# First feed-forward pass: ternary weight preparation split per matrix, with start-up work reordered on the vector, tensor and GpSimd engines

A Trainium2 kernel in raw Bass, reviewed for correctness before it was run.

## The reference

~~~python
import numpy as np
import jax
import jax.numpy as jnp
def _softmax(x, axis=-1):
    return jax.nn.softmax(x, axis=axis)
def _gelu(x):
    return jax.nn.gelu(x, approximate=True)
def _silu(x):
    return jax.nn.silu(x)
def _sigmoid(x):
    return jax.nn.sigmoid(x)
def _layernorm(x, axis=-1, eps=1e-05):
    m = jnp.mean(x, axis=axis, keepdims=True)
    v = jnp.var(x, axis=axis, keepdims=True)
    return (x - m) / jnp.sqrt(v + eps)
def _scatter_add(tgt, idx, src, axis=0):
    return tgt.at[idx].add(src)
def _segment_sum(src, seg, n):
    return jax.ops.segment_sum(src, seg, n)
kernel_name = 'mk_macaron_d1_jaxref_r4_6227c6'
def setup_inputs(seed: int=0):
    np.random.seed(seed)
    _w = jnp.asarray
    def _L0_attn_setup():
        import jax, jax.numpy as jnp
        import numpy as np
        LAMBDA_0 = 1.0
        EPS = 1e-06
        key = jax.random.key(seed)
        ks = jax.random.split(key, 5)
        B, T, D, H = (4, 512, 256, 128)
        x = jax.random.normal(ks[0], (B, T, D), dtype=jnp.float32)
        Wq = jax.random.normal(ks[1], (H, D), dtype=jnp.float32) * D ** (-0.5)
        Wk = jax.random.normal(ks[2], (H, D), dtype=jnp.float32) * D ** (-0.5)
        Wv = jax.random.normal(ks[3], (H, D), dtype=jnp.float32) * D ** (-0.5)
        Wo = jax.random.normal(ks[4], (D, H), dtype=jnp.float32) * H ** (-0.5)
        bq = jnp.zeros((H,), jnp.float32)
        bk = jnp.zeros((H,), jnp.float32)
        bv = jnp.zeros((H,), jnp.float32)
        bo = jnp.zeros((D,), jnp.float32)
        return {'x': x, 'Wq': Wq, 'bq': bq, 'Wk': Wk, 'bk': bk, 'Wv': Wv, 'bv': bv, 'Wo': Wo, 'bo': bo}
    _L0_attn_in = _L0_attn_setup()
    def _L0_ffn_setup():
        import jax, jax.numpy as jnp
        import numpy as np
        EMB = 256
        FF = 4 * EMB
        def _ternary(w):
            scale = jnp.maximum(jnp.mean(jnp.abs(w)), 1e-08)
            w_t = jnp.clip(jnp.round(w / scale), -1.0, 1.0)
            return w + jax.lax.stop_gradient(w_t - w)
        key = jax.random.key(seed)
        kx, k1, k2, kb1, kb2 = jax.random.split(key, 5)
        x = jax.random.normal(kx, (4, 512, EMB), dtype=jnp.float32)
        lim1 = 1.0 / np.sqrt(EMB)
        lim2 = 1.0 / np.sqrt(FF)
        W1 = jax.random.uniform(k1, (FF, EMB), jnp.float32, -lim1, lim1)
        b1 = jax.random.uniform(kb1, (FF,), jnp.float32, -lim1, lim1)
        W2 = jax.random.uniform(k2, (EMB, FF), jnp.float32, -lim2, lim2)
        b2 = jax.random.uniform(kb2, (EMB,), jnp.float32, -lim2, lim2)
        return {'x': x, 'W1': W1, 'b1': b1, 'W2': W2, 'b2': b2}
    _L0_ffn_in = _L0_ffn_setup()
    _d = {'L0_attn_x': _L0_attn_in['x'], 'L0_attn_Wq': _L0_attn_in['Wq'], 'L0_attn_bq': _L0_attn_in['bq'], 'L0_attn_Wk': _L0_attn_in['Wk'], 'L0_attn_bk': _L0_attn_in['bk'], 'L0_attn_Wv': _L0_attn_in['Wv'], 'L0_attn_bv': _L0_attn_in['bv'], 'L0_attn_Wo': _L0_attn_in['Wo'], 'L0_attn_bo': _L0_attn_in['bo'], 'L0_ffn_W1': _L0_ffn_in['W1'], 'L0_ffn_b1': _L0_ffn_in['b1'], 'L0_ffn_W2': _L0_ffn_in['W2'], 'L0_ffn_b2': _L0_ffn_in['b2']}
    _x0 = _d['L0_attn_x']
    _d['L0_attn_x'] = jax.random.normal(jax.random.fold_in(jax.random.key(seed), 1), (8, 1024, 256), dtype=_x0.dtype)
    del _x0
    return _d
def reference(L0_attn_x, L0_attn_Wq, L0_attn_bq, L0_attn_Wk, L0_attn_bk, L0_attn_Wv, L0_attn_bv, L0_attn_Wo, L0_attn_bo, L0_ffn_W1, L0_ffn_b1, L0_ffn_W2, L0_ffn_b2):
    def _L0_attn_ref(x, Wq, bq, Wk, bk, Wv, bv, Wo, bo):
        import jax, jax.numpy as jnp
        import numpy as np
        LAMBDA_0 = 1.0
        EPS = 1e-06
        B, T, D = x.shape
        H = Wq.shape[0]
        Q = jnp.einsum('btd,hd->bth', x, Wq) + bq
        K = jnp.einsum('btd,hd->bth', x, Wk) + bk
        V = jnp.einsum('btd,hd->bth', x, Wv) + bv
        A0 = jnp.broadcast_to(jnp.eye(H, dtype=jnp.float32) / LAMBDA_0, (B, H, H))
        M0 = jnp.zeros((B, H, H), jnp.float32)
        def step(carry, qkv):
            A, M = carry
            q, k, v = qkv
            s_t = jnp.sum(k * q, axis=-1, keepdims=True)
            u = k / (jnp.linalg.norm(k, axis=-1, keepdims=True) + EPS)
            Au = jnp.einsum('bij,bj->bi', A, u)
            denom = 1.0 + jnp.sum(u * Au, axis=-1, keepdims=True)
            A = A - jnp.einsum('bi,bj->bij', Au, Au) / denom[..., None]
            z = Au / denom
            alpha = s_t * z
            M = M + jnp.einsum('bi,bj->bij', v, alpha)
            o = jnp.einsum('bij,bj->bi', M, q)
            return ((A, M), o)
        qkv = (jnp.swapaxes(Q, 0, 1), jnp.swapaxes(K, 0, 1), jnp.swapaxes(V, 0, 1))
        _, O = jax.lax.scan(step, (A0, M0), qkv)
        O = jnp.swapaxes(O, 0, 1)
        return jnp.einsum('bth,dh->btd', O, Wo) + bo
    def _L0_ffn_ref(x, W1, b1, W2, b2):
        import jax, jax.numpy as jnp
        import numpy as np
        EMB = 256
        FF = 4 * EMB
        def _ternary(w):
            scale = jnp.maximum(jnp.mean(jnp.abs(w)), 1e-08)
            w_t = jnp.clip(jnp.round(w / scale), -1.0, 1.0)
            return w + jax.lax.stop_gradient(w_t - w)
        h = jnp.einsum('bsd,fd->bsf', x, _ternary(W1)) + b1
        h = jax.nn.gelu(h, approximate=False)
        out = jnp.einsum('bsf,df->bsd', h, _ternary(W2)) + b2
        return out
    x = L0_attn_x
    x = x + 0.5 * _L0_ffn_ref(_layernorm(x, axis=-1), L0_ffn_W1, L0_ffn_b1, L0_ffn_W2, L0_ffn_b2)
    x = x + _L0_attn_ref(_layernorm(x, axis=-1), L0_attn_Wq, L0_attn_bq, L0_attn_Wk, L0_attn_bk, L0_attn_Wv, L0_attn_bv, L0_attn_Wo, L0_attn_bo)
    x = x + 0.5 * _L0_ffn_ref(_layernorm(x, axis=-1), L0_ffn_W1, L0_ffn_b1, L0_ffn_W2, L0_ffn_b2)
    return x
_drawn_inputs = setup_inputs
def setup_inputs(seed=0):
    import zlib
    import numpy as np
    out = dict(_drawn_inputs(seed))
    spreads = {'L0_attn_bq': (0.0, 0.1),
     'L0_attn_bk': (0.0, 0.1),
     'L0_attn_bv': (0.0, 0.1),
     'L0_attn_bo': (0.0, 2.0)}
    factors = {'L0_ffn_b1': 8.0, 'L0_ffn_b2': 200.0}
    for name, (base, spread) in spreads.items():
        noise = np.random.default_rng([zlib.crc32(name.encode()), seed]).standard_normal(out[name].shape)
        drawn = base * np.exp(spread * noise) if base else spread * noise
        out[name] = jnp.asarray(drawn.astype(out[name].dtype))
    for name, factor in factors.items():
        out[name] = (out[name] * factor).astype(out[name].dtype)
    return out
~~~

## The kernel before

This version passed the check below.

Parts that the change does not touch are left out, as marked.

~~~python
from contextlib import ExitStack
import concourse.bass as bass
from concourse import mybir
F32 = mybir.dt.float32
F16 = mybir.dt.float16
ALU = mybir.AluOpType
ACT = mybir.ActivationFunctionType
AX_X = mybir.AxisListType.X
P = 128
BATCH, T, D = 8, 1024, 256
H = 128
FF = 1024
DC = D // P
FC = FF // P
TOKENS = BATCH * T
BLOCK = 512
BT = BLOCK // P
NBLOCK = TOKENS // BLOCK
CHUNKS = T // P
NP = BATCH * CHUNKS
GROUP = 4
NG = NP // GROUP
HC = CHUNKS // 2
NSTEP = 2 * BATCH
LN_EPS = 1e-5
NORM_EPS = 1e-6
W = 32
RW = W // 2
NW = P // W
# ... lines 30 to 46 left out
def is_first(st):
    return isinstance(st.n, int) and st.n == 0
def is_last(st, count):
    return isinstance(st.n, int) and st.n == count - 1
def constants(nc, ctx, c):
    def sb(name, shape, dt=F32):
        return ctx.enter_context(nc.sbuf_tensor(name, shape, dt))
# ... lines 54 to 65 left out
class Preparation:
    def __init__(self, nc, ctx, a, c, ps):
        def tmp(name, shape, dt=F32):
            return ctx.enter_context(nc.sbuf_tensor(name, shape, dt))
        def sem(name):
            return ctx.enter_context(nc.semaphore(name))
# ... lines 72 to 75 left out
        self.part = tmp("partial_sums", [P, 2, 32])
        self.colsum = tmp("column_sums", [P, 2])
        self.mean_w = tmp("mean_weights", [P, P])
        self.thr = tmp("thresholds", [P, 2, 2])
        self.below = tmp("below", [P, 2, 2048])
        self.b2_rows = tmp("b2_rows", [P, D])
        self.ps = ps
        self.w_in = [sem("prep_w1_in"), sem("prep_w2_in")]
        self.small_in = sem("prep_small_in")
        self.abs_done = sem("prep_abs_done")
        self.dve = sem("prep_dve_chain")
        self.links = 0
        self.sums_done = sem("prep_sums_done")
        self.mean_done = sem("prep_mean_done")
        self.pool = sem("prep_pool_chain")
        self.consts_done = sem("prep_constants_done")
        self.hb2_done = sem("prep_half_b2_done")
        self.ready = [sem("prep_w1_ready"), sem("prep_w2_ready")]
    def load(self, sp, i):
        view = self.a["W2T" if i else "W1T"].rearrange("(c p) f -> p c f", p=P)
        sp.dma_start(self.raw[i][:].rearrange("p (c f) -> p c f", c=FC if i else DC), view
                     ).then_inc(self.w_in[i], 16)
    def load_small(self, sp):
        sp.dma_start(self.c.b1[:], self.a["b1"]).then_inc(self.small_in, 16)
        sp.dma_start(self.b2_rows[:], self.a["b2"].partition_broadcast(P)).then_inc(self.small_in, 16)
    def absolute(self, act):
        nc = self.nc
        for i in range(2):
            act.wait_ge(self.w_in[i], 16)
            for half in (slice(0, 1024), slice(1024, 2048)):
                nc.scalar.activation(self.absw[:, i, half], self.raw[i][:, half], ACT.Abs).then_inc(self.abs_done, 1)
        act.wait_ge(self.small_in, 32)
        nc.scalar.mul(self.c.hb2[:], self.b2_rows[:], 0.5).then_inc(self.hb2_done, 1)
    def link(self, v, ins):
        self.links += 1
        ins.then_inc(self.dve, 1)
        v.wait_ge(self.dve, self.links)
    def sums(self, v, i):
        nc = self.nc
        for h in range(2):
            v.wait_ge(self.abs_done, 2 * i + h + 1)
            ins = nc.vector.tensor_reduce(
                self.part[:, i, 16 * h:16 * h + 16],
                self.absw[:, i, 1024 * h:1024 * h + 1024].rearrange("p (a b) -> p a b", b=64), AX_X, ALU.add)
        self.link(v, ins)
        nc.vector.tensor_reduce(self.colsum[:, i:i + 1], self.part[:, i], AX_X, ALU.add).then_inc(self.sums_done, 1)
    def means(self, pe):
        pe.wait_ge(self.consts_done, 1)
        pe.wait_ge(self.sums_done, 2)
        self.nc.tensor.matmul(self.ps, self.mean_w[:], self.colsum[:], start=True, stop=True
                              ).then_inc(self.mean_done, 1)
    def thresholds(self, v):
        nc, thr = self.nc, self.thr
        v.wait_ge(self.mean_done, 1)
        self.link(v, nc.vector.tensor_scalar(thr[:, 0], self.ps, 1e-8, 0.5, ALU.max, ALU.mult))
        self.link(v, nc.vector.tensor_scalar(thr[:, 1], thr[:, 0], -1.0, None, ALU.mult))
    def ternary(self, v, i):
        nc, thr = self.nc, self.thr
        self.link(v, nc.vector.tensor_scalar(self.below[:, i], self.raw[i][:], thr[:, 1, i:i + 1], None, ALU.is_lt))
        nc.vector.scalar_tensor_tensor(out=self.tern[i], in0=self.raw[i][:], scalar=thr[:, 0, i:i + 1],
                                       in1=self.below[:, i], op0=ALU.is_gt, op1=ALU.subtract
                                       ).then_inc(self.ready[i], 1)
    def constants(self, pool):
        nc, c = self.nc, self.c
        nc.gpsimd.memset(c.minus_half[:], -0.5)
        nc.gpsimd.memset(c.eps[:], LN_EPS)
        nc.gpsimd.memset(c.plus_half[:], 0.5)
        nc.gpsimd.memset(self.mean_w[:], 1.0 / (FF * D))
        nc.gpsimd.memset(c.ident[:], 0.0)
        nc.gpsimd.memset(c.causal[:], 1.0).then_inc(self.pool, 1)
        pool.wait_ge(self.pool, 1)
        nc.gpsimd.affine_select(out=c.ident[:], in_=c.ident[:], compare_op=ALU.not_equal, fill=1.0,
                                base=0, pattern=[[1, P]], channel_multiplier=-1)
        nc.gpsimd.affine_select(out=c.causal[:], in_=c.causal[:], compare_op=ALU.is_ge, fill=0.0,
                                base=0, pattern=[[1, P]], channel_multiplier=-1).then_inc(self.pool, 1)
        pool.wait_ge(self.pool, 2)
        nc.gpsimd.tensor_copy(c.ident16[:], c.ident[:]).then_inc(self.consts_done, 1)
        pool.wait_ge(self.consts_done, 1)
    def leaf_constants(self, pool):
        nc, c = self.nc, self.c
# ... lines 156 to 164 left out
def feed_forward(nc, name, src, dst, c, a=None):
    x_v = src.rearrange("(n p t) d -> n p t d", p=P, t=BT)
    o_v = dst.rearrange("(n p t) d -> n p t d", p=P, t=BT)
    with ExitStack() as ctx:
        def sb(what, shape, dt=F32):
            return ctx.enter_context(nc.sbuf_tensor(f"{name}_{what}", shape, dt))
        def psum(what, shape, dt=F32):
            return ctx.enter_context(nc.psum_tensor(f"{name}_{what}", shape, dt))
        def sem(what):
            return ctx.enter_context(nc.semaphore(f"{name}_{what}"))
# ... lines 175 to 188 left out
        xo = [sb(f"x_out{s}", [P, BT, D]) for s in range(2)]
        ps_t = [psum(f"ps_t{i}", [P, DC, BLOCK], F16) for i in range(2)]
        ps_h = [psum(f"ps_h{i}", [P, BLOCK]) for i in range(4)]
        ps_y = [psum(f"ps_y{i}", [P, D]) for i in range(2)]
        x_in = [sem(f"x_in{s}") for s in range(2)]
        bn_done = sem("bn_done")
        stats_done = sem("stats_done")
        ve_done = sem("ve_done")
        rstd_done = sem("rstd_done")
        xn_done = sem("xn_done")
        xh_done = sem("xh_done")
        xl_done = sem("xl_done")
        xb_done = sem("xb_done")
        tr_done = sem("tr_done")
        xT_done = sem("xT_done")
        h_done = sem("h_done")
        g_done = sem("g_done")
        hl_done = sem("hl_done")
        y_done = sem("y_done")
        xo_done = sem("xo_done")
        stored = [sem(f"stored{s}") for s in range(2)]
        prep = Preparation(nc, ctx, a, c, ps_y[0][:, 0:2]) if a is not None else None
        def two_ahead(st):
            return not isinstance(st.n, int) or st.n + 2 < NBLOCK
        def run(eng, step):
            steps(eng, NBLOCK, step, tail=3)
        with nc.Block() as block:
            @block.sync
            def _(sp):
                def load(st):
                    if not (isinstance(st.n, int) and st.n < 2):
                        wait(sp, xn_done, st.n - 1)
                        wait(sp, xb_done, st.n - 1)
                    sp.dma_start(x[st.s][:], x_v[st.n]).then_inc(x_in[st.s], 16)
                def step(st):
                    if two_ahead(st):
                        load(st.later(2))
                load(Step(0, 0))
                if prep:
                    prep.load(sp, 0)
                    prep.load(sp, 1)
                    prep.load_small(sp)
                load(Step(0, 1))
                run(sp, step)
            @block.vector
            def _(v):
                def stats(st):
# ... lines 236 to 239 left out
                    v.wait_ge(bn_done, st.n + 1)
                    wait(v, rstd_done, st.n)
                    nc.vector.memset(gate[:], 0.0)
                    for t in range(BT):
                        i = nc.vector.bn_aggr(mv[:, t], bn[:, t])
                    i.then_inc(stats_done, 1)
                def normalise(st):
                    v.wait_ge(rstd_done, st.n + 1)
                    wait(v, xh_done, st.n)
                    wait(v, xl_done, st.n)
                    for t in range(BT):
                        i = nc.vector.tensor_scalar(xn[:, t], x[st.s][:, t], mv[:, t, 0:1], rstd[:, t:t + 1],
                                                    ALU.subtract, ALU.mult)
                    i.then_inc(xn_done, 1)
                def rest(st, f):
                    v.wait_ge(g_done, FC * st.n + f + 1)
                    if f == 0:
                        wait(v, y_done, BT * (st.n - 1)) if not is_first(st) else None
                    nc.vector.tensor_tensor(hl[st.s][:, f], ps_h[f % 4][:], hh[st.s][:, f],
                                            ALU.subtract).then_inc(hl_done, 1)
                def copy_xT(st):
                    v.wait_ge(tr_done, st.n + 1)
                    wait(v, h_done, FC * (st.n - 1)) if not is_first(st) else None
                    nc.vector.tensor_copy(xTh[st.s][:], ps_t[0][:]).then_inc(xT_done, 1)
                    nc.vector.tensor_copy(xTl[st.s][:], ps_t[1][:]).then_inc(xT_done, 1)
                def finish(st, t):
                    v.wait_ge(y_done, BT * st.n + t + 1)
                    if t == 0:
                        v.wait_ge(xb_done, st.n + 1)
                        wait(v, stored[st.s], st.pair * 16)
                    nc.vector.scalar_tensor_tensor(out=xo[st.s][:, t], in0=ps_y[t % 2][:], scalar=0.5,
                                                   in1=xb[st.s][:, t], op0=ALU.mult, op1=ALU.add
                                                   ).then_inc(xo_done, 1)
                def step(st):
                    first, last, prev = is_first(st), is_last(st, NBLOCK), st.later(-1)
                    if not last:
                        normalise(st.later(1))
                    for f in range(FC):
                        rest(st, f)
                        if not first and f in (2, 4, 6):
                            finish(prev, (f - 2) // 2)
                        if f == 5 and not last:
                            copy_xT(st.later(1))
                        if f == 6 and two_ahead(st):
                            stats(st.later(2))
                    if not first:
                        finish(prev, BT - 1)
                stats(Step(0, 0))
                if prep:
                    prep.sums(v, 0)
                normalise(Step(0, 0))
                if prep:
                    prep.sums(v, 1)
                stats(Step(0, 1))
                if prep:
                    prep.thresholds(v)
                    prep.ternary(v, 0)
                copy_xT(Step(0, 0))
                if prep:
                    prep.ternary(v, 1)
                run(v, step)
                for t in range(BT):
                    finish(Step((NBLOCK - 1) // 2, (NBLOCK - 1) % 2), t)
            @block.gpsimd
            def _(pool):
                def rsqrt(st):
                    pool.wait_ge(stats_done, st.n + 1)
                    nc.gpsimd.tensor_tensor(ve[:], mv[:, :, 1], c.eps[:], ALU.add).then_inc(ve_done, 1)
                    pool.wait_ge(ve_done, st.n + 1)
                    wait(pool, xn_done, st.n)
                    nc.gpsimd.tensor_tensor(rstd[:], ve[:], c.minus_half[:], ALU.pow).then_inc(rstd_done, 1)
                def split(st):
                    pool.wait_ge(xh_done, st.n + 1)
                    wait(pool, tr_done, st.n)
                    nc.gpsimd.tensor_tensor(xl[:], xn[:], xh[:], ALU.subtract).then_inc(xl_done, 1)
                def add_bias(st):
                    pool.wait_ge(x_in[st.s], 16 * (st.pair + 1))
                    wait(pool, xo_done, BT * (st.n - 1)) if not is_first(st) else None
                    nc.gpsimd.tensor_tensor(xb[st.s][:], x[st.s][:],
                                            c.hb2[:].unsqueeze(1).to_broadcast([P, BT, D]),
                                            ALU.add).then_inc(xb_done, 1)
                def step(st):
                    if not is_last(st, NBLOCK):
                        split(st.later(1))
                    add_bias(st)
                    if two_ahead(st):
                        rsqrt(st.later(2))
                if prep:
                    prep.constants(pool)
                rsqrt(Step(0, 0))
                if prep:
                    pool.wait_ge(rstd_done, 1)
                    prep.leaf_constants(pool)
                split(Step(0, 0))
                rsqrt(Step(0, 1))
                if prep:
                    pool.wait_ge(prep.hb2_done, 1)
                run(pool, step)
            @block.scalar
            def _(act):
                def high(st):
                    act.wait_ge(xn_done, st.n + 1)
                    wait(act, tr_done, st.n)
                    nc.scalar.activation(xh[:], xn[:], ACT.Copy).then_inc(xh_done, 1)
                def gelu(st, f):
                    act.wait_ge(h_done, FC * st.n + f + 1)
                    if f == 0:
                        wait(act, y_done, BT * (st.n - 1)) if not is_first(st) else None
                    nc.scalar.activation(hh[st.s][:, f], ps_h[f % 4][:], ACT.Gelu, bias=c.b1[:, f:f + 1])
                    nc.scalar.activation(ps_h[f % 4][:], ps_h[f % 4][:], ACT.Gelu,
                                         bias=c.b1[:, f:f + 1]).then_inc(g_done, 1)
                def store(st):
                    wait(act, xo_done, BT * (st.n + 1))
                    act.dma_start(o_v[st.n], xo[st.s][:]).then_inc(stored[st.s], 16)
                def step(st):
                    late = st.later(-2)
                    for f in range(FC):
                        gelu(st, f)
                        if f == 2 and not (isinstance(st.n, int) and st.n < 2):
                            store(late)
                        if f == 0 and not is_last(st, NBLOCK):
                            high(st.later(1))
                if prep:
                    prep.absolute(act)
                high(Step(0, 0))
                run(act, step)
# ... lines 366 to 370 left out
            def _(pe):
                def turn(st):
                    pe.wait_ge(xh_done, st.n + 1)
                    pe.wait_ge(xl_done, st.n + 1)
                    wait(pe, xT_done, 2 * st.n)
                    for i, part in enumerate((xh, xl)):
                        for d in range(DC):
                            for t in range(BT):
                                ins = nc.tensor.transpose(ps_t[i][:, d, t * P:(t + 1) * P],
                                                          part[:, t, d * P:(d + 1) * P], c.ident16[:])
                    ins.then_inc(tr_done, 1)
                def first_product(st, f):
                    if f == 0:
                        pe.wait_ge(xT_done, 2 * (st.n + 1))
                    if not (is_first(st) and f < 4):
                        pe.wait_ge(hl_done, FC * st.n + f - 3)
                    k = 0
                    for d in range(DC):
                        for part in (xTh, xTl):
                            ins = nc.tensor.matmul(ps_h[f % 4][:], c.w1[:, d, f * P:(f + 1) * P], part[st.s][:, d],
                                                   start=(k == 0), stop=(k == 2 * DC - 1))
                            k += 1
                    ins.then_inc(h_done, 1)
                def second_product(st, t, half):
                    if t == 0 and half == 0:
                        pe.wait_ge(hl_done, FC * (st.n + 1))
                    if half == 0 and not (is_first(st) and t < 2):
                        pe.wait_ge(xo_done, BT * st.n + t - 1)
                    for f in range(half * FC // 2, (half + 1) * FC // 2):
                        for part in (hh, hl):
                            ins = nc.tensor.matmul(ps_y[t % 2][:], part[st.s][:, f, t * P:(t + 1) * P], c.w2[:, f],
                                                   start=(f == 0 and part is hh), stop=(f == FC - 1 and part is hl))
                    if half:
                        ins.then_inc(y_done, 1)
                def step(st):
                    first, last, prev = is_first(st), is_last(st, NBLOCK), st.later(-1)
                    for f in range(FC):
                        first_product(st, f)
                        if not first and f > 0:
                            second_product(prev, (f - 1) // 2, (f - 1) % 2)
                        if f == 5 and not last:
                            turn(st.later(1))
                    if not first:
                        second_product(prev, BT - 1, 1)
                if prep:
                    prep.means(pe)
                turn(Step(0, 0))
                if prep:
                    pe.wait_ge(prep.ready[0], 1)
                    pe.wait_ge(prep.ready[1], 1)
                run(pe, step)
                for t in range(BT):
                    for half in range(2):
                        second_product(Step((NBLOCK - 1) // 2, (NBLOCK - 1) % 2), t, half)
def keys(nc, x1, m, c, a):
    x_v = x1.rearrange("(n c t) d -> n t c d", c=HC, t=P)
    uT_v = m.uT.rearrange("(c b) i j -> b i c j", b=BATCH)
    with ExitStack() as ctx:
        def sb(what, shape, dt=F32):
            return ctx.enter_context(nc.sbuf_tensor(f"keys_{what}", shape, dt))
        def psum(what, shape, dt=F32):
            return ctx.enter_context(nc.psum_tensor(f"keys_{what}", shape, dt))
        def sem(what):
            return ctx.enter_context(nc.semaphore(f"keys_{what}"))
        w = sb("wk", [P, DC, H])
        bias = sb("bk", [P, H])
        x = [sb(f"x{s}", [P, HC, D]) for s in range(2)]
        bn = sb("bn", [P, HC, 6])
        gate, no_sum = sb("gate", [P, 1]), sb("no_sum", [P, 1])
        mv = sb("mean_var", [P, HC, 2])
        ve = sb("var_eps", [P, HC])
# ... lines 442 to 461 left out
        ve_done = sem("ve_done")
        rstd_done = sem("rstd_done")
        xn_done = sem("xn_done")
        ta_done = sem("ta_done")
# ... lines 466 to 485 left out
        with nc.Block() as block:
            @block.sync
            def _(sp):
                def load(st):
                    if not (isinstance(st.n, int) and st.n < 2):
                        wait(sp, xn_done, st.n - 1)
                    sp.dma_start(x[st.s][:], x_v[st.n]).then_inc(x_in[st.s], 16)
# ... lines 493 to 512 left out
            def _(v):
# ... lines 514 to 518 left out
                def aggregate(st):
                    v.wait_ge(bn_done, st.n + 1)
                    wait(v, rstd_done, st.n)
                    nc.vector.memset(gate[:], 0.0)
                    for t in range(HC):
                        i = nc.vector.bn_aggr(mv[:, t], bn[:, t])
                    i.then_inc(stats_done, 1)
                def normalise(st):
                    v.wait_ge(rstd_done, st.n + 1)
                    wait(v, ta_done, st.n)
                    for t in range(HC):
                        i = nc.vector.tensor_scalar(xn[:, t], x[st.s][:, t], mv[:, t, 0:1], rstd[:, t:t + 1],
                                                    ALU.subtract, ALU.mult)
                    i.then_inc(xn_done, 1)
                def add_bias(st):
# ... lines 534 to 539 left out
                def add_eps(st):
                    v.wait_ge(norm_done, st.n + 1)
                    wait(v, rnorm_done, st.n)
                    nc.vector.tensor_scalar(norm_eps[:], norm[:], NORM_EPS, None, ALU.add)
                    nc.vector.tensor_scalar(m.knorm[:, bass.ds(st.n * HC, HC)], norm[:], NORM_EPS, None,
                                            ALU.add).then_inc(norm_eps_done, 1)
                def invert(st):
# ... lines 547 to 583 left out
            def _(pool):
                def rsqrt(st):
# ... lines 586 to 588 left out
                    wait(pool, xn_done, st.n)
                    nc.gpsimd.tensor_tensor(rstd[:], ve[:], c.minus_half[:], ALU.pow).then_inc(rstd_done, 1)
                def root(st):
                    pool.wait_ge(ksq_done, st.n + 1)
# ... lines 593 to 633 left out
            def _(pe):
# ... lines 635 to 655 left out
                def squares(st):
# ... lines 657 to 659 left out
                    for j in range(HC):
                        i = nc.tensor.matmul(ps_p[st.s][:, j], u[st.s][:, j], u[st.s][:, j], start=True, stop=True)
                    i.then_inc(p_done, 1)
                def step(st):
# ... lines 664 to 669 left out
LEAF_IN, LEAF_OUT, TURN_N, SCHUR, FIRST, ROWS, COLUMNS, QV, DOTS = (
    "leaf in", "leaf out", "turn n", "schur", "first", "rows", "columns", "qv", "dots")
def make_plan(end, with_qv):
    def qv(first, count):
        return [(QV, first, count), (DOTS, first, count)] if with_qv else []
    assert NSTEP == 16
    return [(LEAF_IN, 0, 32), *qv(0, 6), (LEAF_OUT, 0, 32), (SCHUR, 0, 32),
# ... lines 677 to 683 left out
QV_MAX = 6
BANKS = 4
# ... lines 686 to 705 left out
def y_fill(g):
    return max(2 * g - 1, 0)
def s_fill(g, count):
    return min(2 * g + 2, 2 * count - 1)
def factorise(nc, name, end, m, c, a=None):
    first_time = a is not None
    plan = make_plan(end, first_time)
    fills = Fills(plan)
    with ExitStack() as ctx:
        def sb(what, shape, dt=F32):
            return ctx.enter_context(nc.sbuf_tensor(f"{name}_{what}", shape, dt))
        def psum(what, shape, dt=F32):
            return ctx.enter_context(nc.psum_tensor(f"{name}_{what}", shape, dt))
        def sem(what):
            return ctx.enter_context(nc.semaphore(f"{name}_{what}"))
        KK, Tn, Tt, dinv, ndinv = m.KK, m.Tn, m.Tt, m.dinv, m.ndinv
        prod = sb("rank_one", [P, RW, W])
        mult = [sb(f"multipliers{i}", [P, W]) for i in range(2)]
        dl = sb("lane_dinv", [P, W])
        Y = [sb(f"Y{i}", [P, 512]) for i in range(2)]
# ... lines 726 to 737 left out
        YV = {w: sb(f"Yd_and_V{w}", [P, NP, w]) for w in (32, 64)}
        ps_lane = psum("ps_lane", [P, 2, 512])
        M = ps_lane[:].rearrange("p a (b x) -> p (a b) x", x=2 * W)
        ps = [psum(f"ps{i}", [P, 512]) for i in range(BANKS)]
        ps_q = psum("ps_q", [P, HC, P])
        ps_v = psum("ps_v", [P, HC, H])
# ... lines 744 to 772 left out
        with nc.Block() as block:
# ... lines 774 to 804 left out
            def _(pool):
# ... lines 806 to 813 left out
                def qv(index, n, slot):
# ... lines 815 to 821 left out
                    pool.wait_ge(u_in[s], 16 * (n // 2 + 1))
                    if slot == 0 and n:
                        pool.wait_ge(filled, fills.start[index])
                    nc.gpsimd.tensor_tensor(uq[:, slot], uT[s][:], qT[s][:], ALU.mult).then_inc(uq_done, 1)
                if first_time:
                    nc.gpsimd.memset(ones[:], 1.0).then_inc(ones_done, 1)
# ... lines 828 to 835 left out
            def _(v):
# ... lines 837 to 841 left out
                def leaf(index, o):
                    r = leaf_number(o)
                    R = c.R[r % 2]
                    def multipliers(j):
                        for h in range(2):
                            lanes = slice(h * NP, (h + 1) * NP)
                            shape = [NP, W - 1 - j]
                            i = nc.vector.scalar_tensor_tensor(
                                out=mult[j % 2][lanes, j + 1 - h:W - h], in0=R[lanes, j, j + 1:W], scalar=-1.0,
                                in1=dl[lanes, j:j + 1].to_broadcast(shape), op0=ALU.mult, op1=ALU.mult)
                        return note(i)
                    v.wait_ge(leaf_in, r + 1)
# ... lines 854 to 861 left out
                    for j in range(W - 1):
# ... lines 863 to 865 left out
                        for h in range(2):
                            lanes = slice(h * NP, (h + 1) * NP)
                            i = nc.vector.scalar_tensor_tensor(
                                out=R[lanes, j + 1, window], in0=R[lanes, j, window],
                                scalar=mult[j % 2][lanes, j + 1 - h:j + 2 - h],
                                in1=M[own:own + NP, (j + 1) // 2, window], op0=ALU.mult, op1=ALU.add)
                        i.then_inc(row_done, 1)
                        r0 = (j + 2) // 2
# ... lines 874 to 876 left out
                        if n:
                            v.wait_ge(chain, links[0])
                            i = nc.vector.tensor_tensor(prod[:, :n],
                                                        mult[j % 2][:, 2 * r0::2].unsqueeze(2).to_broadcast(shape),
                                                        R[:, j:j + 1, window].to_broadcast(shape), ALU.mult)
                            product = note(i)
                        v.wait_ge(row_done, W * r + j + 2)
# ... lines 884 to 897 left out
                def leaf_out(index, o):
                    n = fills.start[index] + 4
                    v.wait_ge(filled, n + 1)
                    nc.vector.tensor_copy(dinv[span(o, W)], ps[n % BANKS][0:W, 0:NP])
                    nc.vector.tensor_scalar(ndinv[span(o, W)], ps[n % BANKS][0:W, 0:NP], -1.0, None,
                                            ALU.mult).then_inc(dve_emptied, 1)
                def schur(index, o, w):
                    n, count = groups_of(w)
                    b1, b2 = span(o, w), span(o + w, w)
                    def scale(g):
                        pr = slice(g * n, g * n + n)
                        v.wait_ge(act_emptied, fills.emptied(fills.start[index] + y_fill(g) + 1, "act"))
                        nc.vector.tensor_tensor(YV[w][b1, pr], Y[g % 2][b1].rearrange("i (p j) -> i p j", p=n),
                                                ndinv[b1, pr].unsqueeze(2).to_broadcast([w, n, w]),
                                                ALU.mult).then_inc(yd_done, 1)
                    def update(g):
                        pr = slice(g * n, g * n + n)
                        fill = fills.start[index] + s_fill(g, count)
                        v.wait_ge(filled, fill + 1)
                        nc.vector.tensor_tensor(KK[b2, pr, b2],
                                                ps[fill % BANKS][b2].rearrange("i (p j) -> i p j", p=n),
                                                KK[b2, pr, b2], ALU.add).then_inc(dve_emptied, 1)
                    v.wait_ge(dve_emptied, fills.emptied(fills.start[index], "dve"))
# ... lines 921 to 933 left out
            def _(act):
# ... lines 935 to 939 left out
                def leaf_in_(fill):
                    empty(fill, M[NP:, :, 0:W], ps[fill % BANKS][0:NP].rearrange("p (r x) -> p r x", x=W))
                def leaf_out(first, o):
                    for q in range(4):
                        fill, at = first + q, o + 8 * q
                        empty(fill, Tt[span(o, W), :, at:at + 8],
                              ps[fill % BANKS][0:W].rearrange("j (i p) -> j p i", i=8))
                    if leaf_number(o) + 1 < NW:
                        act.wait_ge(leaf_done, leaf_number(o) + 1)
                        reset_lanes()
                def turn_n(first, o):
                    for q in range(4):
                        fill, at = first + q, o + 8 * q
                        empty(fill, Tn[span(o, W), :, at:at + 8],
                              ps[fill % BANKS][0:W].rearrange("i (j p) -> i p j", j=8))
                def schur(first, o, w):
                    for g in range(groups_of(w)[1]):
                        fill = first + y_fill(g)
                        empty(fill, Y[g % 2][span(o, w)], ps[fill % BANKS][span(o, w)])
                def qv(n):
                    s = n % 2
# ... lines 961 to 969 left out
                def block_out(first, w, at, dst):
                    n, count = groups_of(w)
                    for g in range(count):
                        fill = first + g
                        empty(fill, dst(slice(g * n, g * n + n)),
                              ps[fill % BANKS][at].rearrange("i (p j) -> i p j", p=n))
                reset_lanes()
                if first_time:
                    act.wait_ge(w_in, 64)
                for index, (kind, o, w) in enumerate(plan):
# ... lines 980 to 985 left out
                    elif kind == DOTS:
                        empty(first, m.uq[:, o * HC:(o + w) * HC], ps[first % BANKS][:, :w * HC])
                    elif kind == LEAF_OUT:
                        leaf_out(first, o)
# ... lines 990 to 1000 left out
            def _(pe):
                def free(fill):
                    last = fill - BANKS
                    if last >= 0:
                        user = fills.users[last]
                        pe.wait_ge(act_emptied if user == "act" else dve_emptied,
                                   fills.emptied(last + 1, user))
                    return ps[fill % BANKS]
# ... lines 1009 to 1011 left out
                def leaf_in_(first, o):
# ... lines 1013 to 1020 left out
                    i.then_inc(leaf_in, 1)
                def turn(fill, source, final=None):
                    to = free(fill)
                    for k in range(8):
# ... lines 1025 to 1122 left out
def gram(nc, m, c):
    uT_v, UA_v = (y.rearrange("(g k) i j -> g i k j", k=GROUP) for y in (m.uT, m.UA))
    with ExitStack() as ctx:
        def sb(what, shape, dt=F32):
            return ctx.enter_context(nc.sbuf_tensor(f"gram_{what}", shape, dt))
        def psum(what):
            return [ctx.enter_context(nc.psum_tensor(f"gram_{what}{i}", [P, GROUP, P], F32)) for i in range(2)]
        def sem(what):
            return ctx.enter_context(nc.semaphore(f"gram_{what}"))
# ... lines 1132 to 1141 left out
        with nc.Block() as block:
# ... lines 1143 to 1160 left out
            def _(v):
                def scale(st):
                    if not is_first(st):
                        wait(v, a_done, st.n - 1)
                    nc.vector.tensor_tensor(Td[st.s][:], m.Tn[:, bass.ds(st.n * GROUP, GROUP), :],
                                            m.dinv[:, bass.ds(st.n * GROUP, GROUP)].unsqueeze(2).to_broadcast(group),
                                            ALU.mult).then_inc(td_done, 1)
                def copy_w(st):
                    v.wait_ge(w_done, st.n + 1)
# ... lines 1170 to 1253 left out
def outputs(nc, x1, x2, m, c, a):
    x_v, o_v = (y.rearrange("(b c t) d -> c t b d", b=BATCH, t=P) for y in (x1, x2))
    UA_v, qT_v, v_v = (y.rearrange("(g k) i j -> g i k j", k=GROUP) for y in (m.UA, m.qT, m.v))
    with ExitStack() as ctx:
        def sb(what, shape, dt=F32):
            return ctx.enter_context(nc.sbuf_tensor(f"out_{what}", shape, dt))
        def psum(what, shape):
            return ctx.enter_context(nc.psum_tensor(f"out_{what}", shape, F32))
        def sem(what):
            return ctx.enter_context(nc.semaphore(f"out_{what}"))
# ... lines 1264 to 1283 left out
        with nc.Block() as block:
# ... lines 1285 to 1306 left out
            def _(pool):
                def scale_v(st):
# ... lines 1309 to 1312 left out
                    nc.gpsimd.tensor_tensor(vd[st.s][:], v0[st.s][:], dcol[st.s][:].unsqueeze(2).to_broadcast(group),
                                            ALU.mult).then_inc(vd_done, 1)
                def add_bias(st):
                    pool.wait_ge(x_in[st.s], 16 * (st.pair + 1))
# ... lines 1317 to 1328 left out
            def _(v):
# ... lines 1330 to 1334 left out
                def mask(st):
# ... lines 1336 to 1338 left out
                    nc.vector.tensor_tensor(sc[st.s][:], ps_s[:], c.causal[:].unsqueeze(1).to_broadcast(group),
                                            ALU.mult).then_inc(sc_done, 1)
                def update(st):
                    v.wait_ge(m_done, st.n + 1)
# ... lines 1343 to 1348 left out
                def step(st):
# ... lines 1350 to 1354 left out
                    update(st)
                nc.vector.tensor_tensor(s_all[:], m.knorm[:], m.uq[:], ALU.mult).then_inc(s_done_all, 1)
                v.wait_ge(s_done_all, 1)
                nc.vector.tensor_tensor(s_over_d[:].rearrange("p (c b) -> p b c", b=BATCH),
                                        s_all[:].rearrange("p (b c) -> p b c", b=BATCH),
                                        m.dinv[:].rearrange("p (c b) -> p b c", b=BATCH),
                                        ALU.mult).then_inc(s_done_all, 1)
                v.wait_ge(s_done_all, 2)
                for s in range(2):
# ... lines 1364 to 1447 left out
def macaron(nc, a, out):
    def dram(name, shape):
        return nc.dram_tensor(name, shape, F32, kind="Internal").ap()
# ... lines 1451 to 1454 left out
    with ExitStack() as ctx:
# ... lines 1456 to 1458 left out
        with ExitStack() as own:
            m.KK, m.Tn, m.Tt = (own.enter_context(nc.sbuf_tensor(n, [P, NP, P], F32)) for n in ("KK", "Tn", "Tt"))
            m.dinv, m.ndinv = (own.enter_context(nc.sbuf_tensor(n, [P, NP], F32)) for n in ("dinv", "minus_dinv"))
            m.knorm, m.uq = (own.enter_context(nc.sbuf_tensor(n, [P, NP], F32)) for n in ("k_norms", "u_dot_q"))
# ... lines 1463 to 1468 left out
def kernel(**inputs):
# ... lines 1470 to 1487 left out
    for k, v in laid.items():
        arrays[f"in_{k}"] = np.ascontiguousarray(v)
        aps[k] = nc.dram_tensor(f"in_{k}", v.shape, _mybir.dt.from_np(v.dtype), kind="ExternalInput").ap()
    out = nc.dram_tensor("out_x", (TOKENS, D), F32, kind="ExternalOutput").ap()
# ... lines 1492 to 1495 left out
~~~

## The change

The start-up of the first feed-forward pass should stop waiting for both weight matrices before the first product can run. Each matrix gets its own mean matmul, threshold pair and ternary rounding, so W1 is ready early, and W2 is rounded in the middle of block 0's step, before the second product needs it. On GpSimd, the low-half split of block 0 moves ahead of the leaf constants, so the first transposes are not held back. The arithmetic of the rounding stays the same.

~~~diff
--- before.py
+++ after.py
@@ -118,20 +118,18 @@
                 self.part[:, i, 16 * h:16 * h + 16],
                 self.absw[:, i, 1024 * h:1024 * h + 1024].rearrange("p (a b) -> p a b", b=64), AX_X, ALU.add)
         self.link(v, ins)
         nc.vector.tensor_reduce(self.colsum[:, i:i + 1], self.part[:, i], AX_X, ALU.add).then_inc(self.sums_done, 1)
-    def means(self, pe):
+    def mean(self, pe, i):
         pe.wait_ge(self.consts_done, 1)
-        pe.wait_ge(self.sums_done, 2)
-        self.nc.tensor.matmul(self.ps, self.mean_w[:], self.colsum[:], start=True, stop=True
+        pe.wait_ge(self.sums_done, i + 1)
+        self.nc.tensor.matmul(self.ps[i], self.mean_w[:], self.colsum[:, i:i + 1], start=True, stop=True
                               ).then_inc(self.mean_done, 1)
-    def thresholds(self, v):
-        nc, thr = self.nc, self.thr
-        v.wait_ge(self.mean_done, 1)
-        self.link(v, nc.vector.tensor_scalar(thr[:, 0], self.ps, 1e-8, 0.5, ALU.max, ALU.mult))
-        self.link(v, nc.vector.tensor_scalar(thr[:, 1], thr[:, 0], -1.0, None, ALU.mult))
     def ternary(self, v, i):
         nc, thr = self.nc, self.thr
+        v.wait_ge(self.mean_done, i + 1)
+        self.link(v, nc.vector.tensor_scalar(thr[:, 0, i:i + 1], self.ps[i], 1e-8, 0.5, ALU.max, ALU.mult))
+        self.link(v, nc.vector.tensor_scalar(thr[:, 1, i:i + 1], thr[:, 0, i:i + 1], -1.0, None, ALU.mult))
         self.link(v, nc.vector.tensor_scalar(self.below[:, i], self.raw[i][:], thr[:, 1, i:i + 1], None, ALU.is_lt))
         nc.vector.scalar_tensor_tensor(out=self.tern[i], in0=self.raw[i][:], scalar=thr[:, 0, i:i + 1],
                                        in1=self.below[:, i], op0=ALU.is_gt, op1=ALU.subtract
                                        ).then_inc(self.ready[i], 1)
@@ -206,9 +204,9 @@
         hl_done = sem("hl_done")
         y_done = sem("y_done")
         xo_done = sem("xo_done")
         stored = [sem(f"stored{s}") for s in range(2)]
-        prep = Preparation(nc, ctx, a, c, ps_y[0][:, 0:2]) if a is not None else None
+        prep = Preparation(nc, ctx, a, c, [y[:, 0:1] for y in ps_y]) if a is not None else None
         def two_ahead(st):
             return not isinstance(st.n, int) or st.n + 2 < NBLOCK
         def run(eng, step):
             steps(eng, NBLOCK, step, tail=3)
@@ -277,8 +275,10 @@
                     for f in range(FC):
                         rest(st, f)
                         if not first and f in (2, 4, 6):
                             finish(prev, (f - 2) // 2)
+                        if first and f == 2 and prep:
+                            prep.ternary(v, 1)
                         if f == 5 and not last:
                             copy_xT(st.later(1))
                         if f == 6 and two_ahead(st):
                             stats(st.later(2))
@@ -288,16 +288,12 @@
                 if prep:
                     prep.sums(v, 0)
                 normalise(Step(0, 0))
                 if prep:
+                    prep.ternary(v, 0)
                     prep.sums(v, 1)
+                copy_xT(Step(0, 0))
                 stats(Step(0, 1))
-                if prep:
-                    prep.thresholds(v)
-                    prep.ternary(v, 0)
-                copy_xT(Step(0, 0))
-                if prep:
-                    prep.ternary(v, 1)
                 run(v, step)
                 for t in range(BT):
                     finish(Step((NBLOCK - 1) // 2, (NBLOCK - 1) % 2), t)
             @block.gpsimd
@@ -326,15 +322,14 @@
                         rsqrt(st.later(2))
                 if prep:
                     prep.constants(pool)
                 rsqrt(Step(0, 0))
+                split(Step(0, 0))
                 if prep:
-                    pool.wait_ge(rstd_done, 1)
+                    pool.wait_ge(xl_done, 1)
                     prep.leaf_constants(pool)
-                split(Step(0, 0))
+                    pool.wait_ge(prep.hb2_done, 1)
                 rsqrt(Step(0, 1))
-                if prep:
-                    pool.wait_ge(prep.hb2_done, 1)
                 run(pool, step)
             @block.scalar
             def _(act):
                 def high(st):
@@ -393,8 +388,10 @@
                     ins.then_inc(h_done, 1)
                 def second_product(st, t, half):
                     if t == 0 and half == 0:
                         pe.wait_ge(hl_done, FC * (st.n + 1))
+                        if prep and is_first(st):
+                            pe.wait_ge(prep.ready[1], 1)
                     if half == 0 and not (is_first(st) and t < 2):
                         pe.wait_ge(xo_done, BT * st.n + t - 1)
                     for f in range(half * FC // 2, (half + 1) * FC // 2):
                         for part in (hh, hl):
@@ -412,13 +409,13 @@
                             turn(st.later(1))
                     if not first:
                         second_product(prev, BT - 1, 1)
                 if prep:
-                    prep.means(pe)
+                    prep.mean(pe, 0)
                 turn(Step(0, 0))
                 if prep:
+                    prep.mean(pe, 1)
                     pe.wait_ge(prep.ready[0], 1)
-                    pe.wait_ge(prep.ready[1], 1)
                 run(pe, step)
                 for t in range(BT):
                     for half in range(2):
                         second_product(Step((NBLOCK - 1) // 2, (NBLOCK - 1) % 2), t, half)
~~~

## The check

The check is the build for the chip, then a run in the instruction-level simulator with its race detector on. The run must end, and the outputs must be finite and agree with the reference within bounds. The ways it can end:

A. it passes
B. a data race: two accesses to the same memory (SBUF, PSUM or DRAM) that nothing orders, a PSUM bank conflict among them
C. a semaphore race: a wait that different increments can meet, or an increment or clear that is not ordered with a wait and can change what the wait sees
D. deadlock or hang: instructions wait on each other for ever, whether the build finds the cycle, the simulator stops, or the run times out
E. NaN or inf turns up in an output or on the way
F. wrong values: finite, but they differ from the reference by more than the check allows
G. a read of memory that was never written or still holds another tile's data, or an access out of bounds
H. the build refuses the kernel: no space, an operand or instruction that the hardware rules do not allow, or a check of the builder such as low-precision accumulation
I. the chip stops the program with an error

## The review, before the run

**Start-up order, traced for a cycle.**
- Vector: `stats(0)`, `sums(0)`, `normalise(0)`, `ternary(0)`, `sums(1)`, `copy_xT(0)`, `stats(1)`, then the steps.
- Tensor: `mean(0)`, `turn(0)`, `mean(1)`, wait `ready[0]`, then the steps.
- GpSimd: constants, `rsqrt(0)`, `split(0)`, leaf constants, wait `hb2_done`, `rsqrt(1)`.
- Scalar: `absolute`, `high(0)`, then the steps.

`ternary(0)` needs `mean_done` 1, which needs `sums_done` 1, signalled earlier on Vector. `copy_xT(0)` needs `tr_done` 1, so `turn(0)` needs `xh_done` and `xl_done` at 1. Those follow from `xn_done` 1, signalled before `ternary(0)`. `mean(1)` needs `sums_done` 2, which Vector gives before `copy_xT(0)`. `hb2_done` depends only on DMAs and `absolute`. No cycle.

**W2 rounding inside step 0.** `ternary(v, 1)` runs after `rest(0, 2)` and waits `mean_done` 2. The tensor engine issues `mean(1)` before `run`, so that wait cannot depend on step 0. `first_product(0, 7)` needs `hl_done` 4, which arrives after the rounding. The rounding needs nothing from that product.

**PSUM reuse.** The two means land in column 0 of `ps_y[0]` and `ps_y[1]`.
- `ps_y[0]`: `ternary(0)` reads it before `ready[0]`, which the tensor engine awaits.
- `ps_y[1]`: `ternary(1)` reads it. `second_product(0, 1)` overwrites it with no `xo_done` wait, but `pe.wait_ge(prep.ready[1], 1)` at t=0, half=0 already covers it.
- If both tensors shared a bank, `mean(1)` still could not meet the read of `ps_y[0]`, because `sums(1)` follows `ternary(0)` on Vector. The read of `ps_y[1]` runs beside products into `ps_h`, which fill whole 2 KiB banks of their own.
- Both means use `start=True` and no group is open in those banks, so clearing written-bits (the Trainium skill, PSUM page) harms nothing.

**Place deserving the least trust.** The `ready[1]` wait is emitted only when `is_first(st)` holds for `prev`, so step 1 must be unrolled with an integer `n`. `steps` is not shown. The scalar engine skips `store(late)` only for integer `st.n < 2`. A register-valued step 1 would have stored block -1 in the version that passed, so step 1 is unrolled. The same test emits `ternary(v, 1)` exactly once. Later blocks inherit the W2 ordering from tensor program order.

**Counts.** `mean_done` reaches 2, with waits at 1 and 2 and one incrementing engine. `sums_done` does the same. `links` is counted in Vector trace order: one per `sums` and three per `ternary`, eight in all. Each `ready[i]` is raised once.

**Same-engine dependencies.** Both threshold writes and `below` go through `link`, so each pointer scalar is complete before use. The Trainium skill's VectorE page says program order alone would not give that.

**GpSimd reorder.** The wait on `rstd_done` becomes a wait on `xl_done`. This is at least as strong, since xl follows xh, xn and rstd. `rsqrt(1)` rewrites `ve` only after `stats_done` 2. `stats(1)` waits `rstd_done` 1, so the earlier read is finished. `rstd` is rewritten after `xn_done` 1. The body of `leaf_constants` is hidden, but its place relative to `constants` is kept, and the code shown uses no leaf constant in this pass.

**Other buffers.** `stats(1)` still follows `normalise(0)` on `mv`. `sums(1)` writes `colsum[:, 1:2]` after `mean_done` 1, so `mean(0)` has finished reading. `add_bias(0)` still follows the `hb2_done` wait.

**Shapes and numerics.** A [P,P] by [P,1] fp32 matmul into [P,1], then [P,1] thresholds, all agree. The formula is unchanged per column. The second pass has `prep` None and skips every new branch. No caller of `means` or `thresholds` remains.

Chances: A 92%, B 3%, C 1%, D 1.5%, E 0.3%, F 0.7%, G 0.5%, H 0.8%, I 0.2%.

Forecast: A.

## The result

The version passed the check.

## Which parts matter

Each of these was run through the same check:

- the change without its part at lines 330 to 336 (from `if prep:`) of the kernel before: passed the check

## Why

The full check passed this version, so no race was reported on the paths it ran and the values stayed within bounds. The reasons below are read from the code. The slips named as breaking it were not run.

**Start-up waits across engines.** Vector now issues `ternary(0)`, `sums(1)`, `copy_xT(0)`, `stats(1)`. The tensor engine issues `mean(0)`, `turn(0)`, `mean(1)`.
- `mean(0)` waits `sums_done` 1, which Vector signals before its first wait on `mean_done`.
- `turn(0)` needs `xh_done` 1 and `xl_done` 1. Both follow `normalise(0)`, which precedes `ternary(0)`.
- `mean(1)` needs `sums_done` 2, signalled before `copy_xT(0)`.

Suppose `mean(1)` stood before `turn(0)` and `copy_xT(0)` before `sums(1)`. Vector would then wait for `tr_done` while the tensor engine waited for `sums_done` 2.

**GpSimd in the same loop.** `rsqrt(1)` waits `stats_done` 2. On Vector, `stats(1)` now stands after `copy_xT(0)`, which needs `turn(0)`, which needs `xl_done` 1 from `split(0)`. So `split(0)` must precede `rsqrt(1)`, and it does. The reverse order on GpSimd would close a cycle.

The run with the old GpSimd order kept also passed. There `split(0)` follows the leaf constants but still precedes `rsqrt(1)`. That edit is therefore not needed for correctness beside the rest of the change, and the full change passed with it.

The moved wait `pool.wait_ge(prep.hb2_done, 1)` adds no cycle. `absolute` precedes `high(0)` on Scalar, and its own waits are only on loads.

**W2 rounding in step 0.** `ternary(1)` follows `rest(0, 2)`, when Vector has raised `hl_done` to 3. `first_product(0, 7)` waits `hl_done` 8·0 + 7 − 3 = 4, so it stalls until the rounding is issued and `rest(0, 3)` is done. The rounding's one wait on another engine is for `mean_done` 2, from a matmul issued before `run`. Had `mean(1)` been placed after `first_product(0, 7)`, the two engines would have waited on each other for ever.

**PSUM and the W2 consumer.** The second mean sits in `ps_y[1]` until `ternary(1)` reads it. The first write over either mean is in `second_product(0, ...)`, behind `pe.wait_ge(hl_done, FC * (st.n + 1))`, which is 8, and `pe.wait_ge(prep.ready[1], 1)`. The PSUM read in `ternary(1)` is also closed by `link` before `rest(0, 3)`, so `hl_done` 8 already covers it.

The final write of the rounded W2 has no `link` after it. `ready[1]` is its explicit order. Without that wait, Vector's program order before the later `rest` increments would still stand between write and read. Whether the detector accepts that was not run.

**Thresholds.** Each one-column write goes through `link` before it is read as a pointer scalar. The formula per column is unchanged.

**Not settled.** `steps`, the binding of `tern` to the weights and the body of `leaf_constants` are not printed. Each other part of the change has no run of its own. No time is shown, so the intended saving is unproved.

## On a chip

The run shows neither a chip result nor a time. The Trainium skill's SBUF page says a GpSimd instruction can block while VectorE runs in a 2-port mode, and that a GpSimd read of SBUF can block behind a VectorE instruction with two SBUF inputs. The moved `ternary` work could therefore delay GpSimd at start-up, which is a matter of speed and was not measured.

## The review in hindsight

The forecast was right. The deciding steps were that `mean(1)` is issued before `run`, so that wait "cannot depend on step 0", and that `ready[1]` stands before the first product written into `ps_y`.

One gap is real. On Vector, the cycle trace stopped at `copy_xT(0)`. The change also moved `stats(1)` behind `copy_xT(0)`, which makes `rsqrt(1)` on GpSimd depend on `split(0)` through `stats_done` 2, `tr_done` 1 and `xl_done` 1. Beyond listing `rsqrt(1)` in GpSimd's order, the review treated it only as a buffer hazard ("rewrites `ve` only after `stats_done` 2") and declared "No cycle" without following that chain. The chain is safe in the code.

The review also gave all the least trust to whether the `ready[1]` wait is emitted. That was a fair place to look, since the wait orders the rounded W2 before its first read. The review did not mention that `hl_done` 8 already comes after `ternary(1)` in Vector's order and covers the `ps_y[1]` read.

## What to carry to other kernels

When start-up work is reordered on several engines at once, write out each engine's new order and follow every wait through all of them, including waits in engines whose own order changed little. When work is inserted into a running step, count the semaphore value its engine has reached there, and check that what it waits for is issued before any instruction that needs a higher value. When one preparation is split in two, find the first consumer of each half and the wait that stands before it.
